# A change to a kernel

A Trainium2 kernel in raw Bass. Each change is traced through the code before it is run; then its result is given, and at the end why.

## The inputs

From the reference program:

~~~python
kernel_name = 'mk_conv_seq_d4_conv_nchw256_r4_bf6723'
~~~

The reference program's inputs, by name, type and shape:

~~~text
x: float32 [16, 64, 32, 32]
L0_conv_w_qkv: float32 [768, 64]
L0_conv_w_proj: float32 [64, 256]
L0_conv_b_proj: float32 [64]
L0_conv_g1: float32 [64]
L0_conv_beta1: float32 [64]
L0_conv_g2: float32 [64]
L0_conv_beta2: float32 [64]
L0_conv_w1: float32 [256, 64]
L0_conv_b1: float32 [256]
L0_conv_w2: float32 [64, 256]
L0_conv_b2: float32 [64]
L1_conv_w1: float32 [64, 64, 3, 3]
L1_conv_g1: float32 [64]
L1_conv_b1: float32 [64]
L1_conv_m1: float32 [64]
L1_conv_v1: float32 [64]
L1_conv_w2: float32 [64, 64, 3, 3]
L1_conv_g2: float32 [64]
L1_conv_b2: float32 [64]
L1_conv_m2: float32 [64]
L1_conv_v2: float32 [64]
L2_conv_weight: float32 [1, 64, 1, 1]
L2_conv_bias: float32 [1, 64, 1, 1]
L3_conv_ln_w: float32 [64]
L3_conv_ln_b: float32 [64]
L3_conv_W_in: float32 [256, 64]
L3_conv_conv_w: float32 [128, 4]
L3_conv_conv_b: float32 [128]
L3_conv_W_x: float32 [36, 128]
L3_conv_W_dt: float32 [128, 4]
L3_conv_b_dt: float32 [128]
L3_conv_A_log: float32 [128, 16]
L3_conv_Dp: float32 [128]
L3_conv_W_out: float32 [64, 128]
~~~

## The kernel

This version passes the check below. Parts that the changes do not touch are left out, as marked.

~~~python
from contextlib import ExitStack
import concourse.bass as bass
from concourse import mybir
ALU = mybir.AluOpType
ACT = mybir.ActivationFunctionType
F32 = mybir.dt.float32
BF16 = mybir.dt.bfloat16
AX_X = mybir.AxisListType.X
P = 128
NB, C, IMG = 16, 64, 32
S = IMG * IMG
HALF = S // 2
# ... lines 13 to 16 left out
INNER = HEADS * DH
GH = P // DH
GROUPS = HEADS // GH
SCALE = float(DH) ** -0.5
# ... lines 21 to 26 left out
        sb = lambda name, shape, dt=F32: ctx.enter_context(nc.sbuf_tensor(name, shape, dt))
# ... lines 28 to 30 left out
        self.DI, self.KC = a["L3_conv_conv_w"].shape
        self.N = a["L3_conv_A_log"].shape[1]
# ... lines 33 to 38 left out
        self.cols = sb("k_cols", [P, 12])
# ... lines 40 to 42 left out
        self.ident = sb("k_ident", [P, P])
# ... lines 44 to 49 left out
        self.a_neg = sb("k_a", [P, self.N])
# ... lines 51 to 59 left out
        a, N, R = self.a, self.N, self.R
# ... lines 61 to 91 left out
def layer_norm_phase(nc, sem, x_d, gain, shift, mean_m, out_d, later):
    with ExitStack() as ctx:
        sb = lambda name, shape, dt=F32: ctx.enter_context(nc.sbuf_tensor(name, shape, dt))
# ... lines 95 to 98 left out
        xn = sb("ln_xn", [P, FLIGHT, S])
# ... lines 100 to 107 left out
        stored = [sem(f"ln_stored{n}") for n in range(FLIGHT // 2)]
# ... lines 109 to 185 left out
def attention_phase(nc, sem, xn_d, wqkvT, ident_bf, attn_d, x_d, later):
# ... lines 187 to 208 left out
    def period_units(stage):
        found, at = [], 0
# ... lines 211 to 217 left out
    UNITS = {stage: period_units(stage) for stage in ("lead", "first", "mid", "last")}
# ... lines 219 to 234 left out
    def same_bank_before(stage, grp, unit):
        at = UNITS[stage].index(unit)
# ... lines 237 to 244 left out
    with ExitStack() as ctx:
        sb = lambda name, shape, dt=F32: ctx.enter_context(nc.sbuf_tensor(name, shape, dt))
        ps = lambda name, shape: ctx.enter_context(nc.psum_tensor(name, shape, F32))
        xn = sb("at_xn", [P, S])
        w = sb("at_w", [P, 3 * INNER])
        ident = sb("at_ident", [P, P], BF16)
# ... lines 251 to 277 left out
        def hs(h):
            return slice(h * HALF, (h + 1) * HALF)
# ... lines 280 to 299 left out
        def _(sp):
# ... lines 301 to 316 left out
            def image(b, stage):
# ... lines 318 to 321 left out
                if stage != "last":
                    at = "first" if stage == "first" else "mid"
# ... lines 324 to 349 left out
        def _(pe):
# ... lines 351 to 356 left out
            def maxima(stage, grp, par, s, heads):
# ... lines 358 to 364 left out
                for h in heads:
                    unit = unit_of(stage, "max", h, s)
# ... lines 367 to 369 left out
            def project(stage, grp, par, kind, half):
                if not executed(stage, kind, half, 0):
                    return
                unit = unit_of(stage, kind, half)
                wait_for_bank(stage, grp, unit)
                n = "qk".index(kind)
                rows = slice(n * C, (n + 1) * C)
                at = n * INNER + (1 - par) * P
                nc.tensor.matmul(ring[:, unit[3], :], w[rows, at:at + P], xn[rows, hs(half)],
                                 start=True, stop=True).then_inc(extra_ready, 1)
            def values_projected(stage, grp, par, half):
# ... lines 381 to 389 left out
                at = 2 * INNER + (1 - par) * P
                rows = slice(half * C, (half + 1) * C)
# ... lines 392 to 400 left out
            def turn(stage, grp, half):
                if not executed(stage, "turn", half, 0):
                    return
                unit = unit_of(stage, "turn", half)
# ... lines 405 to 410 left out
            def denominators(stage, grp, half):
                if not executed(stage, "den", half, 0):
                    return
                unit = unit_of(stage, "den", half)
# ... lines 415 to 430 left out
            def scores(stage, grp, par, s):
                half, kb = divmod(s, KB)
                for h in range(GH):
# ... lines 434 to 436 left out
                    if kb == 0 and h == 1:
                        at = stage if half else stage_before(stage, grp)
# ... lines 439 to 494 left out
        def _(act):
# ... lines 496 to 520 left out
            def period(grp, par, stage):
                for s in range(STEPS):
                    half, kb = divmod(s, KB)
                    closes = stage != "lead" and not (stage == "first" and half == 0)
                    if stage != "lead":
# ... lines 526 to 534 left out
                        for pair in range(2):
                            act.wait_ge(sc_ready, 2 * (STEPS * grp + s) + pair + 1)
                            two = slice(2 * pair, 2 * pair + 2)
                            nc.scalar.activation(probs[:, kb, two, :].rearrange("p h q -> p (h q)"),
                                                 sc[:, two, :].rearrange("p h q -> p (h q)"), ACT.Exp,
                                                 scale=SCALE).then_inc(exp_done, 1)
# ... lines 541 to 548 left out
                    for kind, which in extra.get(s, []):
                        if not executed(stage, kind, which, s):
                            continue
                        unit = unit_of(stage, kind, which)
# ... lines 553 to 563 left out
        def _(dve):
# ... lines 565 to 568 left out
            def reduce(stage, grp, s, heads):
# ... lines 570 to 572 left out
                for h in heads:
                    unit = unit_of(stage, "max", h, s)
# ... lines 575 to 588 left out
            def cast(stage, grp, par, kind, which):
# ... lines 590 to 592 left out
                unit = unit_of(stage, kind, which)
# ... lines 594 to 658 left out
def feed_forward_conv_phase(nc, sem, attn_d, x_d, out_d, total, later):
    ROUNDS = PAIRS // 2
    M = later.M
    PADDED = IMG + 2
    KH = 3
    with ExitStack() as ctx:
        sb = lambda name, shape, dt=F32: ctx.enter_context(nc.sbuf_tensor(name, shape, dt))
        mm, wp, w1, w2, cw, cols, b1c = later.mm, later.wp, later.w1, later.w2, later.cw, later.cols, later.b1c
# ... lines 667 to 687 left out
            sem(f"fc_{n}") for n in ("cleared", "eps_set", "bn_ln", "bn_inv", "bn_tmp", "bn_done", "proj_done", "y_done",
                                     "mean_done", "yc_done", "sq_done", "var_done", "ln_done", "rstd_done", "xhat_done",
                                     "yn_done", "ff1_done", "relu_done", "ff2_done", "y2_done", "pad1_first", "pad1_second",
                                     "conv1_done", "c1_done", "pad2_second",
                                     "conv2_done", "res_done", "out_done", "out_free", "total_done"))
        in_sem = [later.pair0, sem("fc_in1")]
        stored = [sem(f"fc_stored{u}") for u in range(2)]
# ... lines 695 to 698 left out
        def hs(h):
            return slice(h * HALF, (h + 1) * HALF)
# ... lines 701 to 706 left out
        def rows(b):
# ... lines 708 to 805 left out
        def _(act):
# ... lines 807 to 818 left out
            def deviations_and_hidden(i, u):
# ... lines 820 to 823 left out
                for t in range(2 * M):
                    act.wait_ge(ff1_done, (2 * i + u) * 2 * M + t + 1)
                    nc.scalar.activation(hid[:, u, t // M, t % M, :], (B, A)[t % 2][u][:], ACT.Relu,
                                         bias=b1c[:, t % M:t % M + 1]).then_inc(relu_done, 1)
# ... lines 828 to 857 left out
        def _(dve):
# ... lines 859 to 882 left out
            def scale(i, u):
# ... lines 884 to 888 left out
            def add_y(i, u):
                dve.wait_ge(ff2_done, 2 * i + u + 1)
                nc.vector.scalar_tensor_tensor(out=y2[:, u, :], in0=B[u][:], scalar=cols[:, 3:4],
                                               in1=y[:, u, :], op0=ALU.add, op1=ALU.add).then_inc(y2_done, 1)
                dve.wait_ge(y2_done, 2 * i + u + 1)
                for b in range(2):
                    m = nc.vector.tensor_copy(second(pad1, u, b), img(y2[rows(b), u, :]))
# ... lines 896 to 901 left out
            def a_pass(back, front):
# ... lines 903 to 909 left out
                if front:
                    scale(*front)
                dve.wait_ge(conv2_done, 2 * i + u + 1)
                nc.vector.scalar_tensor_tensor(out=res[:, u, :], in0=B[u][:], scalar=bn[:, 5:6],
                                               in1=y2[:, u, :], op0=ALU.mult, op1=ALU.add).then_inc(res_done, 1)
# ... lines 915 to 918 left out
                nc.vector.tensor_tensor(total[:], total[:], acc[:, u:u + 1], ALU.add).then_inc(total_done, 1)
            for stage in (add_x, centre, scale, add_y):
# ... lines 921 to 923 left out
        def _(pool):
            pool.sem_inc(out_free, 2)
            for pad in (pad1, pad2):
                nc.gpsimd.memset(pad[:], 0.0).then_inc(cleared, 1)
            with pool.Fori(0, ROUNDS) as i:
                for u in range(2):
                    pool.wait_ge(out_done, 2 * i + u + 1)
                    pool.dma_start(ov[bass.ds(2 * i + u, 1)].rearrange("a p s -> (a p) s"), out[:, u, :]).then_inc(stored[u], DMA)
                    pool.wait_ge(stored[u], (i + 1) * DMA)
                    pool.sem_inc(out_free, 1)
def whitening_phase(nc, sem, x_d, total, centred, wm, later):
    NC, ITERATIONS = 16, 5
    ROUNDS = PAIRS // 2
    with ExitStack() as ctx:
        sb = lambda name, shape, dt=F32: ctx.enter_context(nc.sbuf_tensor(name, shape, dt))
        pm, mask, ident = later.pm, later.mask, later.ident
# ... lines 940 to 967 left out
        def _(pe):
            pe.wait_ge(later.whitening, later.N_WHITENING * DMA)
            nc.tensor.matmul(small[:, 0:1], pm[:], total[:], start=True, stop=True).then_inc(mean_sum, 1)
            pe.sem_inc(turned_done, 2)
            with pe.Fori(0, ROUNDS) as i:
                for u in range(2):
                    pe.wait_ge(xc_done, 2 * i + u + 3)
                    pe.wait_ge(xt_done, 2 * i + u + 1)
                    for k in range(S // P):
                        m = nc.tensor.transpose(turned[u][:, k * P:(k + 1) * P], xc[:, u, k * P:(k + 1) * P], ident[:])
# ... lines 978 to 997 left out
        def _(act):
            nc.scalar.preload_act_table_set("natural_log_exp_and_others")
            act.sem_inc(xt_done, 2)
            act.sem_inc(kept, 2)
            with act.Fori(0, ROUNDS) as i:
                for u in range(2):
                    act.wait_ge(xc_done, 2 * i + u + 3)
                    nc.scalar.activation(centred[:, bass.ds(2 * i + u, 1), :].rearrange("p a s -> p (a s)"), xc[:, u, :],
                                         ACT.Copy).then_inc(kept, 1)
                    act.wait_ge(turned_done, 2 * i + u + 3)
                    act.wait_ge(gram_done, 2 * i + u + 1)
                    nc.scalar.activation(xt[:, u, :], turned[u][:], ACT.Copy).then_inc(xt_done, 1)
# ... lines 1010 to 1012 left out
            nc.scalar.activation(col[:, 3:4], col[:, 2:3], ACT.Exp, scale=0.5).then_inc(act_step, 1)
        @block.vector
        def _(dve):
            nc.vector.memset(gram[:], 0.0).then_inc(gram_done, 2)
            dve.wait_ge(mean_sum, 1)
            nc.vector.tensor_scalar(mean[:], small[:, 0:1], 1.0 / (NB * S), None, ALU.mult).then_inc(mean_done, 1)
            dve.wait_ge(mean_done, 1)
            dve.sem_inc(xc_done, 2)
            with dve.Fori(0, ROUNDS) as i:
                for u in range(2):
# ... lines 1023 to 1025 left out
                    nc.vector.tensor_scalar(xc[:, u, :], x[:, u, :], mean[:, 0:1], None, ALU.subtract).then_inc(xc_done, 1)
                for u in range(2):
                    dve.wait_ge(gram_part, 2 * i + u + 1)
                    dve.wait_ge(gram_done, 2 * i + u + 2)
                    nc.vector.tensor_tensor(gram[:], gram[:], product[u][:], ALU.add).then_inc(gram_done, 1)
            dve.wait_ge(gram_done, PAIRS + 2)
            nc.vector.tensor_tensor(gram[:], gram[:], mask[:], ALU.mult).then_inc(dve_step, 1)
# ... lines 1033 to 1035 left out
            nc.vector.scalar_tensor_tensor(out=sigma[:], in0=small[:], scalar=1.0 / (NB * S), in1=mask[:],
                                           op0=ALU.mult, op1=ALU.mult).then_inc(dve_step, 1)
            dve.wait_ge(dve_step, 3)
            nc.vector.scalar_tensor_tensor(out=sigma[:], in0=ident[:], scalar=EPS, in1=sigma[:],
                                           op0=ALU.mult, op1=ALU.add).then_inc(dve_step, 1)
            dve.wait_ge(dve_step, 4)
            nc.vector.tensor_tensor(diag[:], sigma[:], ident[:], ALU.mult).then_inc(dve_step, 1)
            dve.wait_ge(dve_step, 5)
            nc.vector.tensor_reduce(col[:, 0:1], diag[:], AX_X, ALU.add).then_inc(dve_step, 1)
# ... lines 1045 to 1047 left out
            nc.vector.tensor_scalar(sn[:], sigma[:], col[:, 1:2], None, ALU.mult).then_inc(dve_step, 1)
            nc.vector.tensor_copy(pw[0][:], ident[:]).then_inc(dve_step, 1)
            for n in range(ITERATIONS):
# ... lines 1051 to 1054 left out
                nc.vector.tensor_scalar(half_q[:], small[:], 0.5, None, ALU.mult).then_inc(dve_step, 1)
                dve.wait_ge(dve_step, 12 + 4 * n)
                nc.vector.scalar_tensor_tensor(out=pw[0][:], in0=pw[0][:], scalar=1.5, in1=half_q[:],
                                               op0=ALU.mult, op1=ALU.subtract).then_inc(dve_step, 1)
            dve.wait_ge(dve_step, 9 + 4 * ITERATIONS)
            dve.wait_ge(act_step, 2)
            nc.vector.tensor_scalar(wm[:], pw[0][:], col[:, 3:4], None, ALU.mult).then_inc(dve_step, 1)
            dve.wait_ge(dve_step, 10 + 4 * ITERATIONS)
def whiten_norm_phase(nc, sem, x, wm, xw_d, xn_d, later):
    ROUNDS = PAIRS // FLIGHT
    with ExitStack() as ctx:
        sb = lambda name, shape, dt=F32: ctx.enter_context(nc.sbuf_tensor(name, shape, dt))
# ... lines 1067 to 1070 left out
        xn = sb("wn_xn", [P, FLIGHT, S])
        mm, cols = later.mm, later.norm_cols
# ... lines 1073 to 1078 left out
        stored = [sem(f"wn_stored{n}") for n in range(FLIGHT // 2)]
# ... lines 1080 to 1088 left out
        def _(pe):
            with pe.Fori(0, ROUNDS) as i:
                for n, (src, done) in enumerate(((x, white_done), (xw, mean_done), (sq, var_done))):
                    for u in range(FLIGHT):
                        if n == 0:
                            pe.wait_ge(ln_done, FLIGHT * i + u + 1)
                        elif n == 1:
# ... lines 1096 to 1099 left out
                        for h in range(2):
                            hs = slice(h * HALF, (h + 1) * HALF)
                            m = nc.tensor.matmul(bank[u][:, hs], (wm if n == 0 else mm)[:], moving[:, hs], start=True, stop=True)
                        m.then_inc(done, 1)
        @block.scalar
        def _(act):
            nc.scalar.preload_act_table_set("natural_log_exp_and_others")
            act.wait_ge(eps_set, 1)
            act.sem_inc(ln_done, FLIGHT)
            with act.Fori(0, ROUNDS) as i:
# ... lines 1110 to 1112 left out
                for u in range(FLIGHT):
                    act.wait_ge(var_done, FLIGHT * i + u + 1)
                    nc.scalar.activation(rstd[:, u, :], bank[u][:], ACT.Ln, bias=eps[:]).then_inc(ln_done, 1)
                    act.wait_ge(ln_done, FLIGHT * i + u + 1 + FLIGHT)
                    nc.scalar.activation(rstd[:, u, :], rstd[:, u, :], ACT.Exp, scale=-0.5).then_inc(rstd_done, 1)
        @block.vector
        def _(dve):
            nc.vector.memset(eps[:], EPS).then_inc(eps_set, 1)
            dve.wait_ge(later.norm, later.N_NORM * DMA)
            with dve.Fori(0, ROUNDS) as i:
                for u in range(FLIGHT):
                    dve.wait_ge(white_done, FLIGHT * i + u + 1)
                    dve.wait_ge(free, FLIGHT * i + u + 1)
                    nc.vector.tensor_scalar(xw[:, u, :], bank[u][:], cols[:, 0:1], cols[:, 1:2], ALU.mult, ALU.add)\
                        .then_inc(xw_done, 1)
                for u in range(FLIGHT):
                    dve.wait_ge(mean_done, FLIGHT * i + u + 1)
                    nc.vector.tensor_tensor(xc[:, u, :], xw[:, u, :], bank[u][:], ALU.subtract).then_inc(xc_done, 1)
                for u in range(FLIGHT):
                    dve.wait_ge(rstd_done, FLIGHT * i + u + 1)
                    nc.vector.tensor_tensor(xn[:, u, :], xc[:, u, :], rstd[:, u, :], ALU.mult).then_inc(xhat_done, 1)
                    dve.wait_ge(xhat_done, FLIGHT * i + u + 1)
                    nc.vector.tensor_scalar(xn[:, u, :], xn[:, u, :], cols[:, 2:3], cols[:, 3:4], ALU.mult, ALU.add)\
                        .then_inc(xn_done, 1)
        @block.gpsimd
        def _(pool):
            pool.sem_inc(free, FLIGHT)
            with pool.Fori(0, ROUNDS) as i:
                for u in range(FLIGHT):
                    pool.wait_ge(xn_done, FLIGHT * i + u + 1)
                    for dst, src in ((xw_d, xw), (xn_d, xn)):
                        pool.dma_start(view(dst)[bass.ds(FLIGHT * i + u, 1)].rearrange("a p s -> (a p) s"), src[:, u, :])\
                            .then_inc(stored[u // 2], DMA)
                    if u % 2:
                        pool.wait_ge(stored[u // 2], 4 * (i + 1) * DMA)
                        pool.sem_inc(free, 2)
def state_space_phase(nc, sem, xn_d, xw_d, rows_d, out_d, later):
    DI, KC, N, R = later.DI, later.KC, later.N, later.R
    assert DI == P and 2 * N == 32
    DEPTH = 4
    SLOTS = 8
    B_LEAD = 6
    assert N % DEPTH == 0 and N % SLOTS == 0
    with ExitStack() as ctx:
        sb = lambda name, shape, dt=F32: ctx.enter_context(nc.sbuf_tensor(name, shape, dt))
        ps = lambda name: ctx.enter_context(nc.psum_tensor(name, [P, S], F32))
        w_in, cw, cols, w_x, w_dt = later.w_in, later.taps, later.ss_cols, later.w_x, later.w_dt
        a_neg, w_out, select, ident = later.a_neg, later.w_out, later.select, later.ident
        w_taps = sb("ss_w_taps", [P, 2, DI])
        w_plain = sb("ss_w_plain", [P, C])
        diag = sb("ss_diag", [P, KC + 1, P])
        xn = sb("ss_xn", [P, S + KC - 1])
        xw = sb("ss_xw", [P, 2, HALF])
        pre = sb("ss_pre", [P, S])
# ... lines 1167 to 1174 stand in the diff
        delta = sb("ss_delta", [P, 2, S])
        du = sb("ss_du", [P, 2, S])
        bc_all = sb("ss_bc_all", [2 * N, 2, S])
        bsb = sb("ss_bsb", [P, SLOTS, S])
        drive = sb("ss_drive", [P, DEPTH, S])
        state = sb("ss_state", [P, 2, S])
        seen = sb("ss_seen", [P, DEPTH, S])
        y_out = sb("ss_y_out", [P, S])
# ... lines 1183 to 1204 stand in the diff
            return (b, par, n + k) if n + k < N else (b + 1, 1 - par, n + k - N)
        @block.sync
        def _(sp):
            def load(dst, src, b, done):
                sp.dma_start(dst, src[bass.ds(b, 1)].rearrange("a c s -> (a c) s")).then_inc(done, DMA)
            sp.sem_inc(stored, 2 * DMA)
            sp.sem_inc(rows_out, DMA)
            def load_x(b):
                load(xn[0:C, KC - 1:], xn_d, b, xn_in)
                load(xn[C:P, KC - 2:KC - 2 + S], xn_d, b, xn_in)
            sp.wait_ge(cleared, 1)
            load_x(0)
            def store(b):
                sp.wait_ge(sum_done, b + 1)
                for h in range(2):
                    sp.dma_start(out_d[bass.ds(b, 1), :, hs(h)].rearrange("a c s -> (a c) s"), res[h * C:(h + 1) * C, :])\
                        .then_inc(stored, DMA)
            def load_xw(b, par):
                for h in range(2):
                    sp.dma_start(xw[h * C:(h + 1) * C, par, :], xw_d[bass.ds(b, 1), :, hs(h)].rearrange("a c s -> (a c) s"))\
                        .then_inc(xw_in, DMA)
            def write_rows(b, par):
                sp.wait_ge(brow_done, b + 1)
                sp.dma_start(rows_d[par], bc_all[0:N, par, :]).then_inc(rows_out, DMA)
            def spread_b(b, par, n):
                if n == 0:
                    sp.wait_ge(rows_out, (b + 2) * DMA)
                if isinstance(b, int) and b == 0:
                    if n >= SLOTS:
                        sp.wait_ge(drive_done, n - SLOTS + 1 + DEPTH)
                else:
# ... lines 1236 to 1246 stand in the diff
            load_xw(0, 0)
            write_rows(0, 0)
            for n in range(B_LEAD):
# ... lines 1250 to 1256 stand in the diff
                    for now in loop_steps(2 * j + g, g):
                        step(*now)
                    between(2 * j + g, g)
            sp.wait_ge(stored, (NB + 1) * 2 * DMA)
            sp.wait_ge(xw_in, (NB + 1) * 2 * DMA)
            sp.wait_ge(xn_in, (NB + 2) * 2 * DMA)
            sp.wait_ge(rows_out, (NB + 2) * DMA)
            for b_slot in b_in:
                sp.wait_ge(b_slot, 2 * NB * DMA)
        @block.tensor
        def _(pe):
            pe.wait_ge(later.ss, later.N_SS * DMA)
            nc.tensor.matmul(aux[:, 0:C], w_in[0:C, 0:DI], ident[0:C, 0:C], start=True, stop=True).then_inc(plain_ready, 1)
            pe.wait_ge(plain_done, 1)
            pe.wait_ge(diag_done, KC + 1)
            for k in range(KC):
# ... lines 1273 to 1306 stand in the diff
                for h in range(2):
                    m = nc.tensor.matmul(dst[:, hs(h)], select[:, first + n, :], bc[0:3 * 2 * N, par, hs(h)],
                                         start=True, stop=True)
                return m
            def add_state(b, par, n):
                pe.wait_ge(seen_done, b * N + n + 2)
                if n == 0:
                    pe.wait_ge(y_step, b + 1)
                    for h in range(2):
                        nc.tensor.matmul(Y[:, hs(h)], diag[:, KC, :], u_in[:, par, hs(h)], start=True, stop=False)
                for h in range(2):
                    m = nc.tensor.matmul(Y[:, hs(h)], ident[:], seen[:, n % DEPTH, hs(h)], start=False, stop=(n == N - 1))
                m.then_inc(y_ready, 1)
            def step(b, par, n):
                if n == 0:
# ... lines 1322 to 1331 stand in the diff
                if n:
                    add_state(0, 0, n - 1)
            with pe.Fori(0, NB // 2) as j:
                for g in range(2):
                    b = 2 * j + g
                    before = (b, g, TURN - 1)
# ... lines 1338 to 1386 stand in the diff
            for n in range(2):
                nc.scalar.activation(w_taps[n * C:(n + 1) * C, :, :],
# ... lines 1389 to 1402 stand in the diff
                act.wait_ge(stored, (b + 1) * 2 * DMA)
                nc.scalar.activation(res[:], aux[:, hs(0)], ACT.Copy).then_inc(res_done, 1)
            def take_y(b):
                act.wait_ge(y_ready, (b + 1) * N + DEPTH)
                act.wait_ge(yv_done, b + 1)
                nc.scalar.activation(y_out[:], Y[:], ACT.Copy).then_inc(y_step, 1)
# ... lines 1409 to 1442 stand in the diff
            with act.Fori(0, NB // 2) as j:
                for g in range(2):
                    for now in loop_steps(2 * j + g, g):
                        step(*now)
        @block.vector
        def _(dve):
            nc.vector.memset(xn[:], 0.0).then_inc(cleared, 1)
            dve.wait_ge(later.ss, later.N_SS * DMA)
            dve.sem_inc(y_step, 1)
            dve.sem_inc(state_done, DEPTH)
            dve.sem_inc(seen_done, 1)
            dve.sem_inc(res_done, 1)
# ... lines 1455 to 1471 stand in the diff
                dve.wait_ge(c_ready, b * N + n + 1)
                dve.wait_ge(y_ready, b * N + n + 1)
                nc.vector.tensor_tensor(seen[:, n % DEPTH, :], state[:, n % 2, :], Cp[:], ALU.mult).then_inc(seen_done, 1)
            for n in range(TURN):
                scan(0, 0, n)
                see(0, 0, n)
            with dve.Fori(0, NB // 2) as j:
                for g in range(2):
                    b = 2 * j + g
                    for now in loop_steps(b, g):
                        scan(*now)
                        see(*now)
        @block.gpsimd
        def _(pool):
            pool.sem_inc(drive_done, DEPTH)
            pool.sem_inc(yv_done, 1)
            def make_drive(b, par, n):
                if n == 0:
                    pool.wait_ge(du_done, b + 1)
# ... lines 1491 to 1526 stand in the diff
                for g in range(2):
                    b = 2 * j + g
                    for now in loop_steps(b, g):
                        step(*now)
                        if now[2] == 0:
# ... lines 1532 to 1543 stand in the diff
        def sem(name):
            return ctx.enter_context(nc.semaphore(name))
        def scratch(name, shape):
            return nc.dram_tensor(name, shape, F32, kind="Internal").ap()
        xn_d = scratch("scratch_xn", [NB, C, S])
        attn_d = scratch("scratch_attn", [NB, INNER, S])
        x2_d = scratch("scratch_x2", [NB, C, S])
        xw_d = scratch("scratch_xw", [NB + 1, C, S])
        xm_d = scratch("scratch_xm", [NB + 2, C, S])
        rows_d = scratch("scratch_rows", [2, 16, S])
        total = ctx.enter_context(nc.sbuf_tensor("total", [P, 1], F32))
        wm = ctx.enter_context(nc.sbuf_tensor("wm", [P, P], F32))
        x = a["x"].rearrange("n c h w -> n c (h w)")
# ... lines 1557 to 1564 left out
def kernel(**inputs):
# ... lines 1566 to 1578 left out
    arrays["ident"] = eye
# ... lines 1580 to 1594 left out
~~~

## The check

Each version is built for the chip and then run in the instruction-level simulator with its race detector on. The run must end, and the outputs must be finite and agree with the reference within bounds. A version can fail by a data race, a semaphore race, a deadlock, NaN or inf, wrong values, a read of memory that it has not written, or a refusal by the build. The simulator fills memory that was never written with NaN and refuses most reads of bytes that still belong to an earlier tile.

## Change 1, to the kernel above

~~~diff
--- before.py
+++ after.py
@@ -1167,8 +1167,10 @@
         u_in = sb("ss_u_in", [P, 2, S])
         gate = sb("ss_gate", [P, 2, S])
         bc = sb("ss_bc", [P, 2, S], BF16)
-        bc_rest = sb("ss_bc_rest", [2 * N, S])
-        bc_mid = sb("ss_bc_mid", [2 * N, S], BF16)
+        tanh_x = sb("ss_tanh_x", [P, S])
+        tanh_z = sb("ss_tanh_z", [P, S])
+        half_bias = sb("ss_half_bias", [P, 1])
+        minus = sb("ss_minus", [4 * N, 2 * N], BF16)
         dt = sb("ss_dt", [P, S])
         soft = [sb(f"ss_soft{n}", [P, S]) for n in range(2)]
         lin = sb("ss_lin", [P, S])
@@ -1183,22 +1185,25 @@
         yv = sb("ss_yv", [P, S])
         res = sb("ss_res", [P, HALF])
         aux, decay, Cp, Y = ps("ss_aux"), ps("ss_decay"), ps("ss_C"), ps("ss_Y")
-        (cleared, a_exp, a_set, xn_in, xw_in, aux_ready, pre_done, plain_ready, plain_done, diag_done, taps_ready, taps_done, u_done, gate_done, hi_done, rest_done,
-         mid_done, low_done, abs_done, exp_done, soft_done, relu_done, delta_done, du_done, brow_done, rows_out, c_ready,
-         first_half_done, decay_done, drive_done, state_done, seen_done, y_ready, y_step, yv_done, out_ready, res_done, sum_done, stored, dt_done) = (
+        (cleared, a_exp, a_set, xn_in, xw_in, aux_ready, pre_done, plain_ready, plain_done, diag_done, const_done,
+         taps_ready, taps_done, tanh_done, u_done, z_done, gate_done, mid_done, low_done, split_open, abs_done,
+         soft_done, relu_done, delta_done, du_done, brow_done, rows_out, c_ready, decay_done, drive_done, state_done,
+         seen_done, y_ready, y_step, yv_done, out_ready, res_done, sum_done, stored, dt_done) = (
             sem(f"ss_{n}") for n in (
-                "cleared", "a_exp", "a_set", "xn_in", "xw_in", "aux_ready", "pre_done", "plain_ready", "plain_done", "diag_done", "taps_ready", "taps_done",
-                "u_done",
-                "gate_done", "hi_done", "rest_done", "mid_done", "low_done", "abs_done", "exp_done", "soft_done",
-                "relu_done", "delta_done", "du_done", "brow_done", "rows_out", "c_ready", "first_half_done", "decay_done", "drive_done",
-                "state_done", "seen_done", "y_ready", "y_step", "yv_done", "out_ready", "res_done", "sum_done", "stored", "dt_done"))
+                "cleared", "a_exp", "a_set", "xn_in", "xw_in", "aux_ready", "pre_done", "plain_ready", "plain_done",
+                "diag_done", "const_done", "taps_ready", "taps_done", "tanh_done", "u_done", "z_done", "gate_done",
+                "mid_done", "low_done", "split_open", "abs_done", "soft_done", "relu_done", "delta_done", "du_done",
+                "brow_done", "rows_out", "c_ready", "decay_done", "drive_done", "state_done", "seen_done", "y_ready",
+                "y_step", "yv_done", "out_ready", "res_done", "sum_done", "stored", "dt_done"))
         b_in = [sem(f"ss_b_in{n}") for n in range(SLOTS)]
         block = ctx.enter_context(nc.Block())
         def hs(h):
             return slice(h * HALF, (h + 1) * HALF)
         TURN = 3
-        LEAD = DEPTH - 2
-        AT_X, AT_Z, AT_BC, AT_REST, AT_DT, AT_MID, AT_SOFT, AT_LOW, AT_DELTA = 5, 7, 8, 9, 10, 11, 12, 12, 13
+        LEAD = DEPTH - 1
+        X0, X1, BC, DT, MID, LOW, Z = range(7)
+        UNIT_AT = {3: X0, 4: X1, 7: BC, 9: DT, 10: MID, 11: LOW, 12: Z}
+        UNITS = 6
         def loop_steps(b, par):
             return [(b, par, n) for n in range(TURN, N)] + [(b + 1, 1 - par, n) for n in range(TURN)]
         def ahead(b, par, n, k):
@@ -1236,11 +1241,11 @@
                     sp.wait_ge(drive_done, b * N + n - SLOTS + 1 + DEPTH)
                 sp.dma_start(bsb[:, n % SLOTS, :], rows_d[par, n:n + 1, :].broadcast_to([P, S])).then_inc(b_in[n % SLOTS], DMA)
             def step(b, par, n):
-                if n == AT_REST:
+                if n == 9:
                     write_rows(b + 1, 1 - par)
                 spread_b(*ahead(b, par, n, B_LEAD))
             def between(b, par):
-                sp.wait_ge(gate_done, b + 2)
+                sp.wait_ge(z_done, 3 * b + 5)
                 load_x(b + 2)
                 store(b)
                 load_xw(b + 1, 1 - par)
@@ -1250,7 +1255,7 @@
                 spread_b(0, 0, n)
             for n in range(TURN):
                 step(0, 0, n)
-            sp.wait_ge(gate_done, 1)
+            sp.wait_ge(z_done, 2)
             load_x(1)
             with sp.Fori(0, NB // 2) as j:
                 for g in range(2):
@@ -1273,34 +1278,54 @@
                 m = nc.tensor.matmul(Cp[0:C, k * DI:(k + 1) * DI], w_plain[:], diag[:, k, :], start=True, stop=True)
             m.then_inc(taps_ready, 1)
             pe.wait_ge(taps_done, 2)
+            pe.wait_ge(const_done, 3)
             def unit(b, par, k):
-                if k == 0:
+                if k == X0:
                     pe.wait_ge(xn_in, (b + 1) * 2 * DMA)
                     if not isinstance(b, int):
                         pe.wait_ge(res_done, b)
-                        pe.wait_ge(relu_done, b)
-                    for h in range(2):
-                        for k in range(KC // 2):
-                            m = nc.tensor.matmul(aux[:, hs(h)], w_taps[:, k, :], xn[:, h * HALF + 2 * k:(h + 1) * HALF + 2 * k],
-                                                 start=(k == 0), stop=(k == KC // 2 - 1))
-                elif k == 1:
-                    pe.wait_ge(pre_done, b + 1)
+                        pe.wait_ge(z_done, 3 * b - 1)
+                if k in (X0, X1):
+                    for tap in range(KC // 2):
+                        m = nc.tensor.matmul(aux[:, hs(k)], w_taps[:, tap, :], xn[:, k * HALF + 2 * tap:(k + 1) * HALF + 2 * tap],
+                                             start=(tap == 0), stop=(tap == KC // 2 - 1))
+                    if k == X1:
+                        m.then_inc(aux_ready, 1)
+                elif k == Z:
+                    pe.wait_ge(low_done, b + 1)
                     for h in range(2):
                         at = KC - 1 - h + h * HALF
                         m = nc.tensor.matmul(aux[:, hs(h)], w_in[h * C:(h + 1) * C, DI:2 * DI], xn[h * C:(h + 1) * C, at:at + HALF],
                                              start=True, stop=True)
-                elif k == 2:
-                    pe.wait_ge(gate_done, b + 1)
+                    m.then_inc(aux_ready, 1)
+                elif k == BC:
+                    pe.wait_ge(pre_done, b + 1)
                     pe.wait_ge(u_done, b + 1)
                     for h in range(2):
                         m = nc.tensor.matmul(aux[0:2 * N + R, hs(h)], w_x[:], u_in[:, par, hs(h)], start=True, stop=True)
-                else:
-                    pe.wait_ge(dt_done, 2 * b + 2)
+                    m.then_inc(aux_ready, 1)
+                elif k == DT:
+                    pe.wait_ge(dt_done, 3 * b + 3)
                     pe.wait_ge(brow_done, b + 1)
                     for h in range(2):
                         rows = slice(2 * N * (h + 1), 2 * N * (h + 1) + R)
                         m = nc.tensor.matmul(aux[:, hs(h)], w_dt[rows, :], dt[rows, hs(h)], start=True, stop=True)
-                m.then_inc(aux_ready, 1)
+                    m.then_inc(aux_ready, 1)
+                elif k == MID:
+                    pe.wait_ge(abs_done, 2 * b + 1)
+                    pe.wait_ge(relu_done, b + 1)
+                    pe.sem_inc(split_open, 1)
+                    for h in range(2):
+                        nc.tensor.matmul(aux[0:2 * N, hs(h)], ident[0:2 * N, 0:2 * N], bc_all[:, par, hs(h)], start=True, stop=False)
+                        m = nc.tensor.matmul(aux[0:2 * N, hs(h)], minus[0:2 * N, :], bc[0:2 * N, par, hs(h)], start=False, stop=True)
+                    m.then_inc(aux_ready, 1)
+                elif k == LOW:
+                    pe.wait_ge(mid_done, b + 1)
+                    pe.sem_inc(split_open, 1)
+                    for h in range(2):
+                        nc.tensor.matmul(aux[0:2 * N, hs(h)], ident[0:2 * N, 0:2 * N], bc_all[:, par, hs(h)], start=True, stop=False)
+                        m = nc.tensor.matmul(aux[0:2 * N, hs(h)], minus[:], bc[0:4 * N, par, hs(h)], start=False, stop=True)
+                    m.then_inc(aux_ready, 1)
             pe.sem_inc(y_ready, DEPTH)
             pe.sem_inc(out_ready, 1)
             def spread(dst, first, b, par, n):
@@ -1322,10 +1347,10 @@
                     pe.wait_ge(low_done, b + 1)
                 pe.wait_ge(seen_done, b * N + n + 1)
                 spread(Cp, N, b, par, n).then_inc(c_ready, 1)
-                for at, k in ((AT_X, 0), (AT_Z, 1), (AT_BC, 2), (AT_DT, 3)):
-                    if n == at:
-                        unit(b + 1, 1 - par, k)
-            for k in range(4):
+            def units(b, par, n):
+                if n in UNIT_AT:
+                    unit(b + 1, 1 - par, UNIT_AT[n])
+            for k in range(7):
                 unit(0, 0, k)
             for n in range(TURN):
                 step(0, 0, n)
@@ -1338,49 +1363,66 @@
                     for now in loop_steps(b, g):
                         step(*now)
                         add_state(*before)
+                        units(*now)
                         before = now
                         if now[2] == TURN - 1:
                             pe.wait_ge(yv_done, b + 2)
-                            pe.wait_ge(relu_done, b + 2)
+                            pe.wait_ge(z_done, 3 * b + 5)
                             for h in range(2):
                                 m = nc.tensor.matmul(aux[h * C:(h + 1) * C, hs(0)], w_out[:], yv[:, hs(h)], start=True, stop=True)
                             m.then_inc(out_ready, 1)
         @block.scalar
         def _(act):
             def take_x(b):
-                act.wait_ge(aux_ready, 4 * b + 1)
-                nc.scalar.activation(pre[:], aux[:], ACT.Identity, bias=cols[:, 0:1]).then_inc(pre_done, 1)
-            def gates(b, par):
-                act.wait_ge(aux_ready, 4 * b + 2)
-                nc.scalar.activation(gate[:, par, :], aux[:], ACT.Silu).then_inc(gate_done, 1)
+                act.wait_ge(aux_ready, UNITS * b + 1)
+                if not isinstance(b, int):
+                    act.wait_ge(u_done, b)
+                nc.scalar.activation(pre[:], aux[:], ACT.Identity, bias=half_bias[:], scale=0.5).then_inc(pre_done, 1)
+            def bend_x(b):
                 act.wait_ge(pre_done, b + 1)
-                nc.scalar.activation(u_in[:, par, :], pre[:], ACT.Silu).then_inc(u_done, 1)
-                nc.scalar.preload_act_table_set("natural_log_exp_and_others")
+                nc.scalar.activation(tanh_x[:], pre[:], ACT.Tanh).then_inc(tanh_done, 1)
+                act.wait_ge(tanh_done, 2 * b + 1)
+                nc.scalar.activation(tanh_x[:], tanh_x[:], ACT.Identity, bias=1.0).then_inc(tanh_done, 1)
+            def bend_z(b):
+                act.wait_ge(aux_ready, UNITS * b + 6)
+                if not isinstance(b, int):
+                    act.wait_ge(gate_done, b)
+                nc.scalar.activation(tanh_z[:], aux[:], ACT.Tanh, scale=0.5).then_inc(z_done, 1)
+            def take_z(b, par):
+                nc.scalar.activation(gate[:, par, :], aux[:], ACT.Identity, scale=0.5).then_inc(z_done, 1)
+                act.wait_ge(z_done, 3 * b + 1)
+                nc.scalar.activation(tanh_z[:], tanh_z[:], ACT.Identity, bias=1.0).then_inc(z_done, 1)
+            def take_hi(b, par):
+                act.wait_ge(aux_ready, UNITS * b + 2)
+                nc.scalar.activation(bc[0:2 * N, par, :], aux[0:2 * N, :], ACT.Copy).then_inc(dt_done, 1)
             def take_dt(b, par):
-                act.wait_ge(aux_ready, 4 * b + 3)
-                nc.scalar.activation(bc[0:2 * N, par, :], aux[0:2 * N, :], ACT.Copy).then_inc(hi_done, 1)
                 for h in range(2):
                     to = 2 * N * (h + 1)
                     nc.scalar.activation(dt[to:to + R, hs(h)], aux[2 * N:2 * N + R, hs(h)], ACT.Copy).then_inc(dt_done, 1)
-            def take_b(b, par):
                 if not isinstance(b, int):
                     act.wait_ge(rows_out, b * DMA)
                 nc.scalar.activation(bc_all[:, par, :], aux[0:2 * N, :], ACT.Copy).then_inc(brow_done, 1)
-            def middles(b, par):
-                act.wait_ge(rest_done, b + 1)
-                nc.scalar.activation(bc_mid[:], bc_rest[:], ACT.Copy).then_inc(mid_done, 1)
-                nc.scalar.activation(bc[2 * N:4 * N, par, :], bc_rest[:], ACT.Copy).then_inc(mid_done, 1)
             def take_delta(b):
-                act.wait_ge(aux_ready, 4 * b + 4)
+                act.wait_ge(aux_ready, UNITS * b + 3)
                 if not isinstance(b, int):
                     act.wait_ge(delta_done, b)
                 nc.scalar.activation(soft[0][:], aux[:], ACT.Abs, bias=cols[:, 1:2]).then_inc(abs_done, 1)
                 nc.scalar.activation(lin[:], aux[:], ACT.Relu, bias=cols[:, 1:2]).then_inc(relu_done, 1)
-            def softplus(b):
-                act.wait_ge(abs_done, b + 1)
-                nc.scalar.activation(soft[0][:], soft[0][:], ACT.Exp, scale=-1.0).then_inc(exp_done, 1)
-                act.wait_ge(exp_done, b + 1)
+            def soft_exp(b):
+                act.wait_ge(abs_done, 2 * b + 1)
+                nc.scalar.activation(soft[0][:], soft[0][:], ACT.Exp, scale=-1.0).then_inc(abs_done, 1)
+            def take_mid(b, par):
+                act.wait_ge(aux_ready, UNITS * b + 4)
+                nc.scalar.activation(bc[2 * N:4 * N, par, :], aux[0:2 * N, :], ACT.Copy).then_inc(mid_done, 1)
+            def take_low(b, par):
+                act.wait_ge(aux_ready, UNITS * b + 5)
+                nc.scalar.activation(bc[4 * N:6 * N, par, :], aux[0:2 * N, :], ACT.Copy).then_inc(low_done, 1)
+                nc.scalar.preload_act_table_set("natural_log_exp_and_others")
+            def soft_log(b):
+                act.wait_ge(abs_done, 2 * b + 2)
                 nc.scalar.activation(soft[1][:], soft[0][:], ACT.Ln, bias=1.0).then_inc(soft_done, 1)
+            def back_to_exp():
+                nc.scalar.preload_act_table_set("exp_and_others")
             act.wait_ge(plain_ready, 1)
             nc.scalar.activation(w_plain[:], aux[:, 0:C], ACT.Copy).then_inc(plain_done, 1)
             act.wait_ge(taps_ready, 1)
@@ -1389,14 +1431,21 @@
                                      Cp[0:C, 0:KC * DI].rearrange("c (k two d) -> c two k d", two=2, d=DI)[:, n, :, :], ACT.Copy)\
                     .then_inc(taps_done, 1)
             act.wait_ge(later.ss, later.N_SS * DMA)
+            nc.scalar.preload_act_table_set("exp_and_others")
+            act.wait_ge(const_done, 3)
             take_x(0)
-            gates(0, 0)
+            bend_x(0)
             nc.scalar.activation(a_neg[:], a_neg[:], ACT.Exp).then_inc(a_exp, 1)
+            take_hi(0, 0)
             take_dt(0, 0)
-            take_b(0, 0)
             take_delta(0)
-            middles(0, 0)
-            softplus(0)
+            soft_exp(0)
+            take_mid(0, 0)
+            take_low(0, 0)
+            soft_log(0)
+            back_to_exp()
+            bend_z(0)
+            take_z(0, 0)
             act.wait_ge(a_set, 1)
             def take_out(b):
                 act.wait_ge(out_ready, b + 2)
@@ -1409,34 +1458,37 @@
             def make_decay(b, par, n):
                 if n == 0:
                     act.wait_ge(delta_done, b + 1)
-                for h in range(2):
-                    if not (isinstance(b, int) and b == 0 and n == 0):
-                        if h == 0:
-                            act.wait_ge(first_half_done, b * N + n)
-                        else:
-                            act.wait_ge(state_done, b * N + n + DEPTH)
-                    nc.scalar.activation(decay[:, hs(h)], delta[:, par, hs(h)], ACT.Exp, scale=a_neg[:, n:n + 1])\
-                        .then_inc(decay_done, 1)
+                if not (isinstance(b, int) and b == 0 and n == 0):
+                    act.wait_ge(state_done, b * N + n + DEPTH)
+                nc.scalar.activation(decay[:], delta[:, par, :], ACT.Exp, scale=a_neg[:, n:n + 1]).then_inc(decay_done, 1)
             def step(b, par, n):
                 make_decay(*ahead(b, par, n, 1))
                 if n == 0 and not isinstance(b, int):
                     take_y(b - 1)
                 if n == TURN - 1 and not isinstance(b, int):
                     take_out(b - 1)
-                if n == AT_X:
+                if n == 4:
                     take_x(b + 1)
-                if n == AT_Z:
-                    gates(b + 1, 1 - par)
-                if n == AT_BC:
+                if n == 5:
+                    bend_x(b + 1)
+                if n == 7:
+                    take_hi(b + 1, 1 - par)
+                if n == 8:
                     take_dt(b + 1, 1 - par)
-                if n == AT_REST:
-                    take_b(b + 1, 1 - par)
-                if n == AT_MID:
-                    middles(b + 1, 1 - par)
-                if n == AT_DT:
+                if n == 9:
                     take_delta(b + 1)
-                if n == AT_SOFT:
-                    softplus(b + 1)
+                if n == 10:
+                    soft_exp(b + 1)
+                    take_mid(b + 1, 1 - par)
+                if n == 11:
+                    take_low(b + 1, 1 - par)
+                if n == 12:
+                    soft_log(b + 1)
+                if n == 13:
+                    back_to_exp()
+                    bend_z(b + 1)
+                if n == 14:
+                    take_z(b + 1, 1 - par)
             make_decay(0, 0, 0)
             for n in range(TURN):
                 step(0, 0, n)
@@ -1455,17 +1507,16 @@
             for k in range(KC + 1):
                 nc.vector.tensor_scalar(diag[:, k, :], ident[:], cw[:, k:k + 1] if k < KC else cols[:, 2:3], None, ALU.mult)\
                     .then_inc(diag_done, 1)
+            nc.vector.tensor_scalar(half_bias[:], cols[:, 0:1], 0.5, None, ALU.mult).then_inc(const_done, 1)
+            for part in range(2):
+                rows = slice(2 * N * part, 2 * N * (part + 1))
+                nc.vector.tensor_scalar(minus[rows, :], ident[rows, rows], -1.0, None, ALU.mult).then_inc(const_done, 1)
             dve.wait_ge(a_exp, 1)
             nc.vector.tensor_scalar(a_neg[:], a_neg[:], -1.0, None, ALU.mult).then_inc(a_set, 1)
             def scan(b, par, n):
                 dve.wait_ge(drive_done, b * N + n + 1 + DEPTH)
-                now = state[:, n % 2, :]
-                dve.wait_ge(decay_done, 2 * (b * N + n) + 1)
-                nc.vector.tensor_tensor_scan(now[:, hs(0)], decay[:, hs(0)], drive[:, n % DEPTH, hs(0)], 0.0,
-                                             ALU.mult, ALU.add).then_inc(first_half_done, 1)
-                dve.wait_ge(first_half_done, b * N + n + 1)
-                dve.wait_ge(decay_done, 2 * (b * N + n) + 2)
-                nc.vector.tensor_tensor_scan(now[:, hs(1)], decay[:, hs(1)], drive[:, n % DEPTH, hs(1)], now[:, HALF - 1:HALF],
+                dve.wait_ge(decay_done, b * N + n + 1)
+                nc.vector.tensor_tensor_scan(state[:, n % 2, :], decay[:], drive[:, n % DEPTH, :], 0.0,
                                              ALU.mult, ALU.add).then_inc(state_done, 1)
             def see(b, par, n):
                 dve.wait_ge(state_done, b * N + n + 1 + DEPTH)
@@ -1491,36 +1542,38 @@
                 pool.wait_ge(b_in[n % SLOTS], (N // SLOTS * b + n // SLOTS + 1) * DMA)
                 pool.wait_ge(state_done, b * N + n + 1)
                 nc.gpsimd.tensor_tensor(drive[:, n % DEPTH, :], du[:, par, :], bsb[:, n % SLOTS, :], ALU.mult).then_inc(drive_done, 1)
-            def low(b, par):
-                pool.wait_ge(mid_done, 2 * b + 2)
-                nc.gpsimd.tensor_tensor(bc[4 * N:6 * N, par, :], bc_rest[:], bc_mid[:], ALU.subtract).then_inc(low_done, 1)
-                pool.wait_ge(low_done, b + 1)
-            def rest(b, par):
-                pool.wait_ge(hi_done, b + 1)
-                pool.wait_ge(brow_done, b + 1)
-                nc.gpsimd.tensor_tensor(bc_rest[:], bc_all[:, par, :], bc[0:2 * N, par, :], ALU.subtract).then_inc(rest_done, 1)
+            def make_u(b, par):
+                pool.wait_ge(tanh_done, 2 * b + 2)
+                nc.gpsimd.tensor_tensor(u_in[:, par, :], tanh_x[:], pre[:], ALU.mult).then_inc(u_done, 1)
+            def make_gate(b, par):
+                pool.wait_ge(z_done, 3 * b + 3)
+                nc.gpsimd.tensor_tensor(gate[:, par, :], tanh_z[:], gate[:, par, :], ALU.mult)\
+                    .then_inc(gate_done, 1)
             def make_yv(b, par):
                 pool.wait_ge(y_step, b + 2)
                 pool.wait_ge(out_ready, b + 1)
+                pool.wait_ge(gate_done, b + 1)
                 nc.gpsimd.tensor_tensor(yv[:], gate[:, par, :], y_out[:], ALU.mult).then_inc(yv_done, 1)
             def add_xw(b, par):
                 pool.wait_ge(res_done, b + 2)
                 pool.wait_ge(xw_in, (b + 1) * 2 * DMA)
                 nc.gpsimd.tensor_tensor(res[:], res[:], xw[:, par, :], ALU.add).then_inc(sum_done, 1)
-            def make_du(b, par):
+            def make_delta(b, par):
                 pool.wait_ge(soft_done, b + 1)
                 pool.wait_ge(relu_done, b + 1)
                 nc.gpsimd.tensor_tensor(delta[:, par, :], lin[:], soft[1][:], ALU.add).then_inc(delta_done, 1)
+            def make_du(b, par):
                 pool.wait_ge(delta_done, b + 1)
                 pool.wait_ge(u_done, b + 1)
                 nc.gpsimd.tensor_tensor(du[:, par, :], delta[:, par, :], u_in[:, par, :], ALU.mult).then_inc(du_done, 1)
             def step(b, par, n):
                 make_drive(*ahead(b, par, n, LEAD))
-            rest(0, 0)
-            low(0, 0)
+            make_u(0, 0)
+            make_delta(0, 0)
             make_du(0, 0)
             for n in range(LEAD):
                 make_drive(0, 0, n)
+            make_gate(0, 0)
             for n in range(TURN):
                 step(0, 0, n)
             with pool.Fori(0, NB // 2) as j:
@@ -1532,12 +1585,13 @@
                             make_yv(b, g)
                         if now[2] == TURN - 1:
                             add_xw(b, g)
-                        if now[2] == AT_REST:
-                            rest(b + 1, 1 - g)
-                        if now[2] == AT_LOW:
-                            pool.wait_ge(drive_done, b * N + AT_LOW + LEAD + 1 + DEPTH)
-                            low(b + 1, 1 - g)
-                        if now[2] == AT_DELTA:
+                        if now[2] == 5:
+                            make_u(b + 1, 1 - g)
+                        if now[2] == 15:
+                            make_gate(b + 1, 1 - g)
+                        if now[2] == 12:
+                            make_delta(b + 1, 1 - g)
+                        if now[2] == 13:
                             make_du(b + 1, 1 - g)
 def conv_transformer_ssm(nc, a, out):
     with ExitStack() as ctx:
~~~

### Trace

1. Hunks in order.
 - Buffers: `bc_rest`, `bc_mid` go; `tanh_x`, `tanh_z` [P,S], `half_bias`, `minus` (bf16 [64,16·2=32]) come.
 - Semaphores: `hi_done`, `rest_done`, `exp_done`, `first_half_done` go; `const_done`, `tanh_done`, `z_done`, `split_open` come. LEAD goes 2→3.
 - SP: waits on `z_done` replace `gate_done`.
 - PE: seven units, six `aux_ready` per image; MID and LOW form residuals in PSUM.
 - ACT: tanh forms, `UNITS * b + k` waits, whole-row decay.
 - DVE: constants, one scan per row.
 - Pool: `make_u`, `make_gate`, `make_delta`, no `rest`/`low`.

2. Constants: N=16, 2N=32, S=1024, DEPTH=4. `aux` [P,1024] fp32 is 4 KiB, two banks; four such tensors fill 8 banks. SBUF growth: two 4 KiB tiles plus 68 bytes, minus 4 KiB and 2 KiB, about 2 KiB. The base total cannot be formed from printed lines.

3. `aux_ready` count for image b: X1 (+1), BC (+2), DT (+3), MID (+4), LOW (+5), Z (+6). Waits: `take_x` +1, `take_hi` +2, `take_delta` +3, `take_mid` +4, `take_low` +5, `bend_z` +6. They match.

4. `dt_done` per image: `take_hi` 1, `take_dt` 2, total 3; DT waits 3b+3. `abs_done`: Abs, Exp, total 2; MID waits 2b+1, so Abs has read `aux`, and `relu_done` b+1 covers Relu. `z_done`: bend_z 1, gate copy 2, add-one 3; `take_z` waits 3b+1, `make_gate` 3b+3. `tanh_done` 2 per image. All agree.

5. Is `aux` overwritten early? X0 of b waits `res_done >= b` for b≥1: DVE adds 1 at start, and `take_out(b-2)` makes the count b. With W_out of image b-2 read at n=TURN-1 of image b-1, X0 of image b is issued at n=3 of b-1, after the out matmul of b-2. Good. It also waits `z_done >= 3b-1` = 3(b-1)+2, the gate copy of b-1. BC waits `pre_done`; DT waits `dt_done` and `brow_done`; LOW waits `mid_done`; Z waits `low_done`. The out matmul waits `z_done 3b+5` = 3(b+1)+2, both reads of Z. Closed, with no unordered reader.

6. Does the wait on `z_done` 3b+2 imply the Tanh read too? `take_z` writes gate (value 2) with no wait on the Tanh. ACT is strict FIFO, and increments are on one engine; the third add waits 3b+1. The count 3b+1 can only be met first by the Tanh, which completes ahead in the FIFO. Same-engine increments already share semaphores in this way in the passing kernel (`dt_done` twice, `mid_done` twice). The third increment follows a wait for 3b+1, yet might meet a 3b+2 target only after the gate copy issued earlier.

7. `split_open`: `pe.sem_inc(split_open, 1)` has no printed waiter. This sem increment, which nobody waits for, is harmless; it also acts as an instruction between wait and matmul.

8. New operands. MID: `ident[0:32,0:32]` fp32 as lhsT, `bc_all` fp32 [32,512]; then `minus[0:32,:]` bf16 with `bc[0:32]` bf16. Output `aux[0:32]`, start=True then start=False in the same bank. fp32 and bf16 matmuls accumulate into fp32 PSUM; each matmul has matching dtypes. The second matmul contracts K=32, output M=32. LOW: K=64, `minus[:]` [64,32] and `bc[0:64]`; rows 32–63 of `minus` are `ident[32:64,32:64]·-1`, an identity. Result x−hi−mid. h=0 and h=1 lie in different banks, so one start clears only its own bank.

9. Is `bc` rows 32–63 written before LOW reads? `take_mid` writes them, LOW waits `mid_done >= b+1`. `bc` rows 0–31 by `take_hi`: LOW and MID follow DT, which waited `dt_done 3b+3`. `bc_all` covered by `brow_done`. Old readers of `bc[:, par]`, Cp/decay spreads for image b−2 among them, are all on PE: PE reads them in order, long ended before the next `aux_ready`, since matmuls complete in order.

10. `spread` at `bc[0:96]` needs all three; the guard `low_done >= b+1` stands at n==0 in step. Low is now written by ACT. Rows 64–95 start at 64, ACT reading PSUM partitions 0–31 and writing 64–95; the old code also moved 0→64 on Pool, and `dt[to...]` moves on ACT from 32 to 64. Legal.

11. Readers of `decay`: the former `decay_done` count was 2 per n, now 1; `scan` waits b·N+n+1. ACT's `make_decay` for index m waits `state_done >= m+DEPTH`, i.e. m scans done with the initial 4. Scan m−1 finished. Closed. Decay is PSUM [P,1024], two banks in one ACT write, as `aux[:]` reads already do.

12. `state[:, n % 2]`: scan m overwrites state of m−2, read by see m−2 on DVE. DVE runs see m−2, then see m−1 (waits `state_done`), then scan m. The wait of see m−1 is for scan m−1, which stands after see m−2 on DVE, so see m−2 has ended when scan m writes. The old code had the same wait in see m−1 ahead of its writes.

13. Pool LEAD=3: drive slot of index m is m%4; `make_drive(m)` waits `state_done >= m+1`, which is m−3 scans done, i.e. scan m−4 complete. Step n makes n+3, needing scan n−1. `bsb` lead is B_LEAD=6 against SLOTS 8: `spread_b` for n+6 waits drive n−2. No cycle. At n=13, drive for (b+1,0) needs `du_done >= b+2`: step(13) runs `make_drive(*ahead(13,3))` = (b+1, 0).

14. So is `make_du` issued before that wait? In the loop the lines are partly hidden, but `step(*now)` is printed first, followed by `if now[2] == 0`, then the block `if now[2] == 13: make_du(b + 1, 1 - g)`. At now[2]=13, Pool first runs `step`, which calls `make_drive(b+1, 1-g, 0)`. There `n == 0` gives `pool.wait_ge(du_done, b + 2)`. `make_du(b+1)` is the only `du_done` increment and comes later on the same Pool queue. Does `ahead` give 13+3=16 → `(b + 1, 1 - par, n + k - N)`? Yes: `n + k < N` is 16<16, false. With the old LEAD=2 it wrapped at n=14, after AT_DELTA=13.

15. Check the count: `du_done` with b=0 needs 2; the prologue `make_du(0,0)` gives 1. The wait in `make_drive` reads `pool.wait_ge(du_done, b + 1)` with b replaced by b+1, so 2. Nothing else printed increments it: the `.then_inc(du_done, 1)` is only in `make_du`. Thus Pool would stop at j=0, g=0, n=13, unless the printed order is altered by a hidden line.

16. Order within the loop: printed context is `step(*now)`, `if now[2] == 0:`, one hidden or hunk-boundary gap, `make_yv(b, g)`, `if now[2] == TURN - 1`, then the unit ifs. The Pool step has only the `make_drive` line. The gap around `if now[2] == 0:` to `make_yv` holds nothing that could issue `make_du`, as file lines 1532 onward are shown in the diff. Pool instructions issue in order, and a semaphore wait on the queue blocks those behind it.

17. Remaining places, briefly. `half_bias` and `minus` are produced by DVE before `a_exp` wait; ACT and PE wait `const_done` 3, no cycle. The prologue `make_drive(0,0,0..2)` follows `make_du(0,0)`. `gate` for `make_yv` is guarded by `gate_done`. Tanh and Exp share a set by the Trainium skill's ScalarE page, and Ln gets its own preload.

18. Forecast: Pool waits at n=13 of the first loop image for `du_done` 2, whose producer stands behind the wait on the same queue. This is met on every schedule; DVE, ACT and PE then stall behind the missing drives. No earlier fault was found, so a hang is the expected first failure.

Verdict before the run: it deadlocks (chance of passing: 4 in 100).

### Result

The version deadlocked.

~~~text
DeadlockException: Deadlock detected!
simulate(): machine quiescent with 10 timeline(s) still parked — deadlock:
  Core 0: PL waits for an instruction of its own.
  The program has branches, so an instruction said to be still to come may never run.
  Core 0: PL is stuck at I-30075 (FusedRegOps, just before kernel.py:1544): ss_du_done (Sem231) is 1 and must be >= 2. PL I-28720 (TensorTensor, kernel.py:1568) would add 1, but comes 4 instructions after this wait, on the same engine; 1 more instruction would add to it.
  Core 0: SP is stuck at I-27302 (DMACopy, kernel.py:1242): ss_drive_done (Sem236) is 20 and must be >= 21. PL I-28643 (TensorTensor, kernel.py:1544) adds 1 on each pass of its loop, and PL is stuck in that loop at I-30075; 31 more instructions would add to it.
  Core 0: DVE is stuck at I-28404 (RegisterAlu, just before kernel.py:1519): ss_drive_done (Sem236) is 20 and must be >= 21. PL I-28643 (TensorTensor, kernel.py:1544) adds 1 on each pass of its loop, and PL is stuck in that loop at I-30075; 31 more instructions would add to it.
  Core 0: ACT is stuck at I-28070 (Activation, kernel.py:1463): ss_state_done (Sem237) is 20 and must be >= 21. DVE I-28277 (TensorScalarPtr, kernel.py:1519) adds 1 on each pass of its loop, and DVE
~~~

## Trying a fix

Steps 14 and 15 found it: PL holds `ss_du_done` at 1, needs 2, and its own `make_du` add stands 4 instructions later. `LEAD = DEPTH - 1` set it off. `make_du` must precede step 13; moving it to step 12, after `make_delta`, keeps the longer lead.

~~~diff
--- before.py
+++ after.py
@@ -1592,5 +1592,5 @@
                         if now[2] == 12:
                             make_delta(b + 1, 1 - g)
-                        if now[2] == 13:
+                        if now[2] == 12:
                             make_du(b + 1, 1 - g)
 def conv_transformer_ssm(nc, a, out):
~~~

`make_du` now precedes the `make_drive` that waits for it. At step 12 drives through row 15 are issued, so `soft_log`, which needs scan 12, can still arrive and `make_delta` cannot close a new cycle. No count or buffer changes. The remaining risk is a fault behind the hang: a race over `z_done`, whose gate copy and final add rely on ACT order, or values from the new tanh and split paths. Chance of passing: 80 in 100.

The patched version passed the check.

The run confirms that producing `du_done` one step earlier ends the deadlock, and that the rest of the change passes with it; it tells nothing apart about the separate hunks. The patched version was not run on a chip. The patch cures the fault: `LEAD` stays at 3, and nothing of the change is given up. Only the place of `make_du` moves, and Pool's `make_du` still waits on `delta_done` and `u_done`.

## Why change 1 failed

A wait whose only producer stands later on the same in-order queue can never be met; the rule comes from the code and the message. With `LEAD` 2 the wrap came at n = 14, after `AT_DELTA` = 13, which protected these lines. A chip would hang too (not run): the Trainium skill's TensorE page gives GPSIMD strict FIFO per Q7, and its hang page names unsatisfiable waits as a cause.

The trace in hindsight. The forecast before the first run was right, by the real cause. Steps 14 and 15 decided it.

A false phrase, which touches nothing: step 9, "Cp/decay spreads". Only `spread(Cp, N, b, par, n)` is printed; `decay` is written by ACT's `ACT.Exp`.

Steps 14 to 16 are wrong that lines of Pool's loop are, or may be, hidden: its body is printed whole, in the listing up to `if now[2] == 0:` and from `make_yv(b, g)` on in the diff. The data-ordering checks in steps 5 to 11 are supported under the simulator only, by the patched version.

To carry over. When a lookahead constant on a queue grows, find the step at which the lookahead wraps into the next image, and check that every count it then waits for which only that same queue produces is produced earlier on it.
